# A change to a kernel

A Trainium2 kernel in raw Bass. Each change is traced through the code before it is run; then its result is given, and at the end why.

## The inputs

From the reference program:

~~~python
kernel_name = 'mk_adaln_ffn_d2_seqx_r8_ae1ce8'
~~~

The reference program's inputs, by name, type and shape:

~~~text
x: float32 [64, 32, 512]
cond_128: float32 [64, 128]
fside_S_0: float32 [32]
L0_cond_W0: float32 [128, 128]
L0_cond_b0: float32 [128]
L0_cond_W1: float32 [128, 128]
L0_cond_b1: float32 [128]
L0_cond_W2: float32 [128, 8]
L0_cond_b2: float32 [8]
L0_cond_weight: float32 [8, 32, 32, 1]
L0_cond_bias_k: float32 [8, 32]
L0_ffn_gate_q: int32 [1376, 512]
L0_ffn_gate_scale: float32 [1376]
L0_ffn_gate_A: float32 [512, 32]
L0_ffn_gate_B: float32 [32, 1376]
L0_ffn_up_q: int32 [1376, 512]
L0_ffn_up_scale: float32 [1376]
L0_ffn_up_A: float32 [512, 32]
L0_ffn_up_B: float32 [32, 1376]
L0_ffn_down_q: int32 [512, 1376]
L0_ffn_down_scale: float32 [512]
L0_ffn_down_A: float32 [1376, 32]
L0_ffn_down_B: float32 [32, 512]
L1_cond_weight: float32 [32, 8, 9]
L1_cond_c_weight: float32 [32, 128]
L1_ffn_weight: float32 [512, 512]
~~~

## The kernel

This version passes the check below. Parts that the changes do not touch are left out, as marked.

~~~python
from contextlib import ExitStack
import concourse.bass as bass
from concourse import mybir
F32 = mybir.dt.float32
F32R = mybir.dt.float32r
BF16 = mybir.dt.bfloat16
I32 = mybir.dt.int32
ACT = mybir.ActivationFunctionType
ALU = mybir.AluOpType
AX_X = mybir.AxisListType.X
P = 128
B, S, H = 64, 32, 512
TOKENS = B * S
I = 1376
R = 32
EXPERTS = 8
TAPS, PAD = 9, 4
CONV_GROUPS = 4
Q_ZERO, Q_STEP, LR_SCALE = 7.5, 0.005, 0.02
FP8_MAX, AMAX_MIN = 448.0, 1e-12
HC = H // P
IC = -(-I // P)
GROUPS = TOKENS // P
GB = P // S
TILE = 512
TILES = TOKENS // TILE
TG = TILE // P
PHASES = H // P
SHIFTS = 3
Q = 2 * GB
CG = S // CONV_GROUPS
STEPS = (1,) + (2,) * (GROUPS // 2 - 1) + (1,)
RING = 8
WARM = (5, 4, 1, 7)
XT = 4
CONV_AFTER = (3, 3, 2, 8)
CONV_FROM = tuple(sum(CONV_AFTER[:j]) for j in range(TG))
XMAX, WMAX = PHASES * GROUPS, PHASES * GROUPS + 2
W_SPREAD = 5
W_STEPS = 4
ROUND_SCALE, ROUND_MIN = 2.0 ** 20, 1.5 * 2.0 ** 14
COND_WIDTHS = (B, P, P, EXPERTS, 1, 1, EXPERTS)
COND_AT = tuple(sum(COND_WIDTHS[:n]) for n in range(len(COND_WIDTHS)))
COND_COLS = sum(COND_WIDTHS)
OB = P // S
def width(ic):
    return min(P, I - ic * P)
def build(nc, x, cond_pack, cond_w, bias_k, gate_q, up_q, gate_s, up_s,
          lr_a, gate_b, up_b, down_q, down_s, down_a, down_b, conv_w, ctx_w, fside, ffn_w,
          batch_mask, ident_in, sel_in, turned, out):
    with ExitStack() as ctx:
        def sb(name, shape, dt, stack=ctx):
            return stack.enter_context(nc.sbuf_tensor(name, shape, dt))
        def sem(name):
            return ctx.enter_context(nc.semaphore(name))
        ps = ctx.enter_context(nc.psum_tensor("ps", [P, 8, 512], F32))
        x_nat = sb("x_nat", [P, GROUPS, H], F32)
        conv_wt = sb("conv_wt", [P, SHIFTS, 2, P], F32R)
        ctx_rhs = sb("ctx_rhs", [B, GB, 2, S], F32R)
        ctx_pick = sb("ctx_pick", [B, GROUPS], F32R)
        stage = sb("stage", [P, 2, H], F32R)
        diag = sb("diag", [P, P], F32)
        ident = sb("ident", [P, P], F32)
        ones = sb("ones", [P, P], F32)
        y_buf = sb("y_buf", [P, 2, H], F32)
        small = sb("small", [P, 64], F32)
        amax = sb("amax", [P, WMAX + HC], F32)
        x1_hi = sb("x1_hi", [P, HC, TILE], F32R)
        x1_lo = sb("x1_lo", [P, HC, TILE], F32R)
        down_w = sb("down_w", [P, IC, H], F32R)
        gate_b4 = sb("gate_b4", [P, I], F32R)
# ... lines 72 to 75 left out
        down_sb = sb("down_sb", [P, H], F32)
        agg_b = sb("agg_b", [P, TOKENS], F32)
        mix = sb("mix", [P, GROUPS, P], F32)
        a_buf = sb("a_buf", [P, 2, TILE], F32)
        b_buf = sb("b_buf", [P, 2, TILE], F32)
        sel = sb("sel", [P, 2, P], F32R)
        gate_sc = sb("gate_sc", [P, IC], F32)
        up_sc = sb("up_sc", [P, IC], F32)
        pd_hi = sb("pd_hi", [2 * R, TILE], F32R)
        pd_lo = sb("pd_lo", [2 * R, TILE], F32R)
        t4d = sb("t4d", [P, TILE], F32R)
        phase1 = ExitStack()
        gate_w = sb("gate_w", [P, HC * I], F32R, phase1)
        up_w = sb("up_w", [P, HC * I], F32R, phase1)
        h_hi = sb("h_hi", [P, IC, TILE], F32R, phase1)
        h_lo = sb("h_lo", [P, IC, TILE], F32R, phase1)
        phase1.close()
        early = ExitStack()
        pad_gate = sb("pad_gate", [P, 2 * HC * I], F32, early)
        cond_in_sb = sb("cond_in_sb", [P, COND_COLS], F32, early)
        h0 = sb("h0", [P, B], F32, early)
        h1 = sb("h1", [P, B], F32, early)
        logits = sb("logits", [B, EXPERTS], F32, early)
        probs = sb("probs", [B, EXPERTS], F32, early)
        att = sb("att", [B, EXPERTS], F32, early)
        att_t = sb("att_t", [EXPERTS, B], F32, early)
        stat = sb("stat", [B, 4], F32, early)
        bias_k_sb = sb("bias_k_sb", [EXPERTS, S], F32, early)
        cond_w_sb = sb("cond_w_sb", [EXPERTS, S // OB, P], F32, early)
        att_bias = sb("att_bias", [EXPERTS, B, S], F32, early)
        stage_lr_a = sb("stage_lr_a", [P, HC, 2, R], F32, early)
        stage_sel = sb("stage_sel", [P, 2, P], F32, early)
        stage_conv = sb("stage_conv", [P, SHIFTS, P], F32, early)
        stage_mask = sb("stage_mask", [B, GB + GROUPS], F32, early)
        stage_side = sb("stage_side", [B, S], F32, early)
        stage_ctx_w = sb("stage_ctx_w", [P, S], F32, early)
        used = 4 * (COND_COLS + 2 * B + 3 * EXPERTS + B + 4 + S + S // OB * P + B * S + HC * 2 * R + 2 * P
                    + SHIFTS * P + GB + GROUPS + S + S)
        pad_h = sb("pad_h", [P, (4 * IC * TILE - used) // 4 + 32], F32, early)
        stage_gate_b = sb("stage_gate_b", [P, I], F32, early)
        stage_up_b = sb("stage_up_b", [P, I], F32, early)
        stage_down_b = sb("stage_down_b", [P, H], F32, early)
        stage_down_a = sb("stage_down_a", [P, IC, R], F32, early)
        early.close()
        cond_sb, w0_sb, w1_sb, w2_sb, b0_sb, b1_sb, b2_sb = (
            cond_in_sb[0:rows, COND_AT[n]:COND_AT[n] + COND_WIDTHS[n]]
            for n, rows in enumerate((P, P, P, P, P, P, B)))
        phase2 = ExitStack()
        t_t = sb("t_t", [P, HC, TOKENS], F32, phase2)
        xt_own = [sb(f"xt{n}", [P, Q, P + 2], F32R, phase2) for n in range(2)]
        pad_2 = sb("pad_2", [P, 2 * HC * I - HC * TOKENS - 2 * Q * (P + 2)], F32, phase2)
        v16 = sb("v16", [P, 2, 2 * H], BF16, phase2)
        m16 = sb("m16", [P, 2, 2 * H], BF16, phase2)
        v_plus = sb("v_plus", [P, 2, 2 * H], F32, phase2)
        q_raw = sb("q_raw", [P, 2, 2 * H], BF16, phase2)
        q_fp8 = sb("q_fp8", [P, 2, 2 * H], BF16, phase2)
# ... lines 132 to 134 left out
            t[:].rearrange("p c t -> p (c t)")[:, 0:Q * (P + 2)].rearrange("p (q n) -> p q n", q=Q)
            for t in (x1_hi, x1_lo)]
        conv_part = b_buf
        ffn_f = mix[:].rearrange("p g q -> p (g q)")
        ffn_q = agg_b[:, 0:TOKENS // 2].bitcast(BF16)
        w_abs16 = agg_b[:, TOKENS // 2:TOKENS // 2 + H // 2].bitcast(BF16)
        w_m16 = agg_b[:, TOKENS // 2 + H // 2:TOKENS // 2 + H].bitcast(BF16)
        w_plus = agg_b[:, TOKENS // 2 + H:TOKENS // 2 + 2 * H]
        cond_in = sem("cond_in")
        mixw_in = sem("mixw_in")
        x_in = [sem(f"x_in{t}") for t in range(TILES)]
        lr_in = sem("lr_in")
        lrb_in = sem("lrb_in")
        scale_in = sem("scale_in")
        down_in = sem("down_in")
        conv_in = sem("conv_in")
        q_in = [sem(f"q_in{n}") for n in range(RING)]
        ffn_in = sem("ffn_in")
        out_done = [sem(f"out_done{n}") for n in range(2)]
        const_set = sem("const_set")
        mix_zero = sem("mix_zero")
        h0_mm, h0_act = sem("h0_mm"), sem("h0_act")
        h1_mm, h1_act = sem("h1_mm"), sem("h1_act")
        logit_mm = sem("logit_mm")
        soft = sem("soft")
        exp_done = sem("exp_done")
        att_tr = sem("att_tr")
        att_ready = sem("att_ready")
        mix_mm = sem("mix_mm")
        mix_ready = sem("mix_ready")
        aggb_mm, aggb_ready = sem("aggb_mm"), sem("aggb_ready")
        ctx_mm, ctx_sum, ctx_full = sem("ctx_mm"), sem("ctx_sum"), sem("ctx_full")
        ctx_hi, ctx_ready = sem("ctx_hi"), sem("ctx_ready")
        q_ready = sem("q_ready")
# ... lines 169 to 174 left out
        xs_ready = sem("xs_ready")
        x1_hi_ready, x1_lo_ready = sem("x1_hi_ready"), sem("x1_lo_ready")
        p_mm, p_hi_ready, p_lo_ready = sem("p_mm"), sem("p_hi_ready"), sem("p_lo_ready")
        sel_mm, t4_hi_ready, t4_lo_ready = sem("sel_mm"), sem("t4_hi_ready"), sem("t4_lo_ready")
        q_mm, l_mm = sem("q_mm"), sem("l_mm")
# ... lines 180 to 208 left out
        def slot_width(n):
            kind, ic = slots[n]
            return H if kind == "down" else HC * width(ic)
        def slot(n):
            return x_nat[:, GROUPS - RING + n % RING, 0:slot_width(n)].bitcast(I32)
        def slot_dram(n):
            kind, ic = slots[n]
            a = {"gate": gate_q, "up": up_q, "down": down_q}[kind]
            return a[:, H * ic:H * ic + slot_width(n)]
        def slot_weights(n):
            kind, ic = slots[n]
            w = {"gate": gate_w[:], "up": up_w[:], "down": down_w[:].rearrange("p c n -> p (c n)")}[kind]
            return w[:, H * ic:H * ic + slot_width(n)]
        def bank(ic, n):
            return 4 * (ic % 2) + n
        split_buf = [a_buf[:, 1, :], b_buf[:, 1, :], a_buf[:, 0, :], b_buf[:, 0, :]]
        p_hi, p_lo = h_hi[:, IC - 2, :], h_lo[:, IC - 2, :]
        t4 = [h_hi[:, IC - 1, :], h_lo[:, IC - 1, :]]
        steps = [(sum(STEPS[:n]), k) for n, k in enumerate(STEPS)]
        def by_chunk(ap, k):
            return ap[:, 0:k * H].rearrange("p (c q) -> p c q", c=HC)
        def conv_out(g, part):
            banks = ps[:, 2 * (g % 2):2 * (g % 2) + 2, :].rearrange("p k (b m n) -> p (k b) m n", b=2, m=2)
            return banks[:, :, part, :]
        def plain(ap):
            return ap.bitcast(F32)
        def x_tile(dram, t):
            return dram[t * TILE:(t + 1) * TILE, :].rearrange("(g p) h -> p g h", p=P)
        def spread_mix(copy, q, args):
            for b in range(GB):
                src = ps[q * S:(q + 1) * S, 5, :].rearrange("p (o g b) -> p b g o", g=GROUPS, b=GB)[:, b]
                dst = mix[b * S:(b + 1) * S, :, b * S:(b + 1) * S].rearrange("p g (o q) -> p q g o", q=OB)[:, q]
                last = copy(dst, src, *args)
            return last
        block = ctx.enter_context(nc.Block())
        @block.sync
        def _(sp):
            sp.dma_start(cond_in_sb[:], cond_pack).then_inc(cond_in, 16)
            sp.dma_start(cond_w_sb[:].rearrange("k o p -> k (o p)"), cond_w).then_inc(mixw_in, 16)
            sp.dma_start(bias_k_sb[:], bias_k).then_inc(mixw_in, 16)
            sp.dma_start(ident[:], ident_in).then_inc(lr_in, 16)
            sp.dma_start(stage_sel[:].rearrange("p m q -> p (m q)"), sel_in).then_inc(lr_in, 16)
            sp.dma_start(stage_lr_a[:].rearrange("p c m r -> p (c m r)"), lr_a).then_inc(lr_in, 16)
            sp.dma_start(x_nat[:, 0:TG, :], x_tile(x, 0)).then_inc(x_in[0], 16)
            def load_slot(n):
                if n >= RING:
                    sp.wait_ge(q_ready, n - RING + 1)
                sp.dma_start(slot(n), slot_dram(n)).then_inc(q_in[n % RING], 16)
            for n in range(4):
                load_slot(n)
            sp.dma_start(stage_gate_b[:], gate_b).then_inc(lrb_in, 16)
            sp.dma_start(stage_up_b[:], up_b).then_inc(lrb_in, 16)
            sp.dma_start(gate_sc[:], gate_s).then_inc(scale_in, 16)
            sp.dma_start(up_sc[:], up_s).then_inc(scale_in, 16)
            for n in range(4, RING):
                load_slot(n)
            sp.dma_start(down_sb[:], down_s).then_inc(down_in, 16)
            sp.dma_start(stage_down_a[:].rearrange("p c r -> p (c r)"), down_a).then_inc(down_in, 16)
            sp.dma_start(stage_down_b[:], down_b).then_inc(down_in, 16)
            sp.dma_start(stage_conv[:].rearrange("p s n -> p (s n)"), conv_w).then_inc(conv_in, 16)
            sp.dma_start(stage_mask[:], batch_mask).then_inc(conv_in, 16)
            sp.dma_start(stage_side[:], fside).then_inc(conv_in, 16)
            sp.dma_start(stage_ctx_w[:], ctx_w).then_inc(conv_in, 16)
            for n in range(RING, 2 * IC):
                load_slot(n)
            sp.dma_start(x_nat[:, TG:2 * TG, :], x_tile(x, 1)).then_inc(x_in[1], 16)
            for n in range(2 * IC, 3 * IC):
                load_slot(n)
            sp.wait_ge(q_ready, 3 * IC)
            for t in range(2, TILES):
                sp.dma_start(x_nat[:, t * TG:(t + 1) * TG, :], x_tile(x, t)).then_inc(x_in[t], 16)
            def store(g):
                sp.wait_ge(stage_hi_ready, g + 1)
                sp.wait_ge(stage_lo_ready, g + 1)
                sp.dma_start(turned[g].rearrange("m p h -> p m h"), plain(stage[:])).then_inc(stored, 16)
            def load(g):
                sp.wait_ge(stored, 16 * (g + 1))
                if g < XT:
                    sp.wait_ge(q_mm, 2 * TILES * IC)
                    sp.wait_ge(xt_zero, XT)
                else:
                    sp.wait_ge(conv_mm, g - XT + 1)
                sp.dma_start(plain(xt[g % XT][:, :, 1:P + 1]),
                             turned[g].rearrange("m (b c) (k n) -> (c k) (m b) n", b=GB, n=P)).then_inc(xt_in[g % XT], 16)
            for g in range((TILES - 1) * TG):
                if g == (TILES - 1) * TG - 1:
# ... lines 295 to 299 left out
            for j in range(TG):
                for g in range(CONV_FROM[j] + XT, min(CONV_FROM[j] + CONV_AFTER[j] + XT, GROUPS)):
                    if j == TG - 1 and g == GROUPS - 3:
                        store(GROUPS - 1)
                    load(g)
                if j < TG - 1:
# ... lines 306 to 313 left out
        def _(pe):
            mm = nc.tensor.matmul
            def keep_clock(n):
                for _ in range(n):
                    mm(ps[:, 7, 0:P], ones[:], ones[:], start=True, stop=True)
            pe.wait_ge(const_set, 1)
            keep_clock(WARM[0])
            pe.wait_ge(cond_in, 16)
            mm(ps[:, 0, 0:B], w0_sb, cond_sb, start=True, stop=True).then_inc(h0_mm, 1)
            keep_clock(WARM[1])
            pe.wait_ge(h0_act, 1)
            mm(ps[:, 1, 0:B], w1_sb, h0[:], start=True, stop=True).then_inc(h1_mm, 1)
            keep_clock(WARM[2])
            pe.wait_ge(h1_act, 1)
            mm(ps[0:B, 2, 0:EXPERTS], h1[:], w2_sb, start=True, stop=True).then_inc(logit_mm, 1)
            keep_clock(WARM[3])
            pe.wait_ge(soft, 4)
            pe.wait_ge(lr_in, 3 * 16)
            nc.tensor.transpose(ps[0:EXPERTS, 3, 0:B], att[:], ident[0:B, 0:B]).then_inc(att_tr, 1)
            pe.wait_ge(att_ready, 1)
            pe.wait_ge(mixw_in, 2 * 16)
            for o in range(S // OB):
                last = mm(ps[:, 5, o * B:(o + 1) * B], cond_w_sb[:, o, :], att_t[:], start=True, stop=True)
            last.then_inc(mix_mm, 1)
            def mixed_bias(t):
                mm(ps[:, 4 + t, :], ones[0:EXPERTS, :],
                   att_bias[:].rearrange("k b s -> k (b s)")[:, t * TILE:(t + 1) * TILE],
                   start=True, stop=True).then_inc(aggb_mm, 1)
            pe.wait_ge(att_ready, 2)
            mixed_bias(0)
            def condition(t):
                pe.wait_ge(x_in[t], 16)
                for c in range(HC):
                    for g in range(t * TG, (t + 1) * TG):
                        last = mm(ps[:, c, (g % TG) * P:(g % TG + 1) * P], x_nat[:, g, c * P:(c + 1) * P],
                                  mix[:, g, :], start=True, stop=True)
                    last.then_inc(cond_mm, 1)
                    yield
            def down_repeat(t):
                pe.wait_ge(pd_hi_ready, t + 1)
                pe.wait_ge(pd_lo_ready, t + 1)
                mm(ps[:, 7, :], sel[0:2 * R, 0, :], pd_hi[:], start=True, stop=False)
                mm(ps[:, 7, :], sel[0:2 * R, 0, :], pd_lo[:], start=False, stop=True).then_inc(seld_mm, 1)
            def down_low_rank(t, j):
                if j == 0:
                    pe.wait_ge(t4d_hi_ready, t + 1)
                    pe.wait_ge(t4d_lo_ready, t + 1)
                mm(ps[:, 6 + j % 2, :], t4d[:, j * P:(j + 1) * P], down_b4[:],
                   start=True, stop=True).then_inc(down_l_mm, 1)
            def down(t, j):
                if j == 0:
# ... lines 365 to 369 left out
                for ic in range(IC):
                    k = width(ic)
                    if j == 0:
                        pe.wait_ge(h_lo_ready, t * IC + ic + 1)
                        if t == 0:
                            pe.wait_ge(q_ready, 2 * IC + ic + 1)
                    if j == 1 and ic == 3:
                        down_repeat(t)
                    if j == 1 and ic == 8:
                        down_low_rank(t, 0)
                    for part in (h_hi, h_lo):
                        first, end = ic == 0 and part is h_hi, ic == IC - 1 and part is h_lo
                        if j == 0:
                            low = mm(ps[0:2 * R, 6, :], down_a_w[0:k, ic].rearrange("p m r -> p (m r)"),
# ... lines 384 to 391 left out
            def quantised(t, ic, m):
                if t == 0:
                    pe.wait_ge(q_ready, 2 * ic + m + 1)
                w = (gate_w, up_w)[m]
                k = width(ic)
                for c in range(HC):
                    for part in (x1_hi, x1_lo):
                        last = mm(ps[0:k, bank(ic, 2 * m), :], w[:, H * ic + c * k:H * ic + (c + 1) * k],
                                  part[:, c, :], start=c == 0 and part is x1_hi, stop=c == HC - 1 and part is x1_lo)
                last.then_inc(q_mm, 1)
            def low_rank(t, ic, m):
                w = (gate_b4, up_b4)[m]
                mm(ps[0:width(ic), bank(ic, 2 * m + 1), :], w[:, ic * P:ic * P + width(ic)], t4[m],
                   start=True, stop=True).then_inc(l_mm, 1)
            def spread(diagonal, to, mm_sem):
                pe.wait_ge(diagonal, 1)
                mm(ps[:, to, 0:P], ones[:], diag[:], start=True, stop=True).then_inc(mm_sem, 1)
            def convolve(g):
                pe.wait_ge(xt_in[g % XT], 16 * (g // XT + 1))
# ... lines 411 to 414 left out
                if g >= 2:
                    pe.wait_ge(z_ready, g - 1)
                for b in range(GB):
                    to = ps[:, 2 * (g % 2) + b // 2, :]
                    if b % 2 == 0:
                        mm(to.rearrange("p (q f o) -> p q f o", q=4, f=PHASES),
                           ctx_pick[:, g:g + 1].to_broadcast([B, P]),
                           ctx_rhs[:, b:b + 2].rearrange("b q m o -> b (q m) o").unsqueeze(2)
                           .to_broadcast([B, 4, PHASES, S]), start=True, stop=False)
                    for k in range(SHIFTS):
                        for m in range(2):
                            last = mm(to[:, b % 2 * 2 * P:(b % 2 + 1) * 2 * P], xt[g % XT][:, m * GB + b, k:k + P],
                                      conv_wt[:, k].rearrange("p m n -> p (m n)"), start=False,
                                      stop=b % 2 == 1 and m == 1 and k == SHIFTS - 1)
                last.then_inc(conv_mm, 1)
            pe.wait_ge(mix_ready, 2)
            for _ in condition(0):
                pass
            pe.wait_ge(att_ready, 3)
            for t in range(1, TILES):
                mixed_bias(t)
            pe.wait_ge(conv_in, 4 * 16)
            pe.wait_ge(aggb_ready, 1)
            mm(ps[0:B, 4, 0:S], cond_sb, stage_ctx_w[:], start=True, stop=True).then_inc(ctx_mm, 1)
            pe.wait_ge(aggb_ready, TILES)
            pe.wait_ge(ctx_sum, 1)
            for t in range(TILES):
                if t == 0:
                    pe.wait_ge(lra_ready, 1)
                pe.wait_ge(x1_hi_ready, (t + 1) * HC)
                pe.wait_ge(x1_lo_ready, (t + 1) * HC)
                for c in range(HC):
                    for part in (x1_hi, x1_lo):
                        last = mm(ps[:, bank(0, 1), :], lr_a_w[:, c].rearrange("p m v r -> p (m v r)"),
                                  part[:, c, :], start=c == 0 and part is x1_hi,
                                  stop=c == HC - 1 and part is x1_lo)
                last.then_inc(p_mm, 1)
                quantised(t, 0, 0)
                quantised(t, 0, 1)
                pe.wait_ge(p_hi_ready, t + 1)
                pe.wait_ge(p_lo_ready, t + 1)
                if t > 0:
                    pe.wait_ge(y_ready, t * TG)
                for m in range(2):
                    mm(ps[:, bank(1, 2 * m + 1), :], sel[:, m, :], p_hi, start=True, stop=False)
                    mm(ps[:, bank(1, 2 * m + 1), :], sel[:, m, :], p_lo, start=False, stop=True).then_inc(sel_mm, 1)
                if t == 0:
                    pe.wait_ge(lrb_ready, 2)
                for m in range(2):
                    quantised(t, 1, m)
                    pe.wait_ge(t4_hi_ready, 2 * t + m + 1)
                    pe.wait_ge(t4_lo_ready, 2 * t + m + 1)
                    low_rank(t, 0, m)
                low_rank(t, 1, 0)
                low_rank(t, 1, 1)
                for ic in range(2, IC):
                    for m in range(2):
                        pe.wait_ge((g_ready, u_ready)[m], t * IC + ic - 1)
                        if t == TILES - 1 and ic == W_SPREAD and m == 0:
                            spread(w_diag, bank(ic, 1), w_row_mm)
                        quantised(t, ic, m)
                        if t == TILES - 1 and ic == W_SPREAD and m == 0:
                            pe.wait_ge(w_steps, 1)
                        low_rank(t, ic, m)
                for j in range(TG):
                    down(t, j)
                    if t + 1 < TILES and j == TG - 2:
                        for _ in condition(t + 1):
                            pass
# ... lines 484 to 488 left out
            for n, (g, k) in enumerate(steps):
# ... lines 490 to 492 left out
                for j in range(k):
                    for c in range(HC):
                        last = mm(ps[:, 2 * (n % 2) + j, :], by_chunk(q_fp8[:, n % 2], k)[:, c, j * P:(j + 1) * P],
                                  ffn_q[:, c * H:(c + 1) * H], start=c == 0, stop=c == HC - 1)
                last.then_inc(ffn_mm, 1)
        @block.scalar
        def _(act):
            copy, activation = ACT.Copy, nc.scalar.activation
            act.wait_ge(cond_in, 16)
            act.wait_ge(h0_mm, 1)
# ... lines 503 to 507 left out
            act.wait_ge(lr_in, 3 * 16)
            activation(sel[:], stage_sel[:], copy)
            activation(lr_a_w[:, :, :, 0, :], stage_lr_a[:], copy).then_inc(lra_hi, 1)
            act.wait_ge(mix_mm, 1)
            act.wait_ge(mix_zero, 1)
            for q in range(2, OB):
                last = spread_mix(activation, q, (copy,))
            last.then_inc(mix_ready, 1)
            def split_mixed(t):
                for c in range(HC):
                    act.wait_ge(xs_ready, t * HC + c + 1)
                    activation(x1_hi[:, c, :], split_buf[c], copy).then_inc(x1_hi_ready, 1)
            def keep_bias(t):
                act.wait_ge(aggb_mm, t + 1)
                activation(agg_b[:, t * TILE:(t + 1) * TILE], ps[:, 4 + t, :], copy).then_inc(aggb_ready, 1)
            keep_bias(0)
            act.wait_ge(lrb_in, 2 * 16)
            activation(gate_b4[:], stage_gate_b[:], copy).then_inc(lrb_hi, 1)
            activation(up_b4[:], stage_up_b[:], copy).then_inc(lrb_hi, 1)
            split_mixed(0)
            for t in range(1, TILES):
                keep_bias(t)
            act.wait_ge(down_in, 3 * 16)
            activation(down_a_w[:, :, 0, :], stage_down_a[:], copy).then_inc(down_hi, 1)
            activation(down_b4[:], stage_down_b[:], copy).then_inc(down_hi, 1)
            act.wait_ge(conv_in, 4 * 16)
            activation(conv_wt[:, :, 0, :], stage_conv[:], copy).then_inc(conv_hi, 1)
            activation(ctx_pick[:], stage_mask[:, GB:], copy).then_inc(ctx_ready, 1)
            act.wait_ge(ctx_full, 1)
            activation(ctx_rhs[:, :, 0, :], y_buf[0:B, 1, 0:P].rearrange("b (q o) -> b q o", q=GB),
                       copy).then_inc(ctx_hi, 1)
            def down_high(t):
                act.wait_ge(pd_mm, t + 1)
                activation(pd_hi[:], ps[0:2 * R, 6, :], copy, scale=LR_SCALE).then_inc(pd_hi_ready, 1)
                yield
                act.wait_ge(seld_mm, t + 1)
                activation(t4d[:], ps[:, 7, :], copy).then_inc(t4d_hi_ready, 1)
                yield
            def h_high(t, ic):
                n = t * IC + ic
                act.wait_ge(h_ready, n + 1)
                k = width(ic)
                activation(h_hi[0:k, ic, :], a_buf[0:k, ic % 2, :], copy).then_inc(h_hi_ready, 1)
            def stage_high(g):
                act.wait_ge(x2_ready, g + 1)
                if g > 0:
                    act.wait_ge(stored, 16 * g)
                activation(stage[:, 0, :], x_nat[:, g, :], copy).then_inc(stage_hi_ready, 1)
            def conv_low(g):
                act.wait_ge(conv_mm, g + 1)
                if g == 0:
                    act.wait_ge(h_ready, TILES * IC)
                if g >= 2:
                    act.wait_ge(z_ready, g - 1)
                activation(conv_part[:, g % 2, :].rearrange("p (b n) -> p b n", b=GB), conv_out(g, 1),
                           copy).then_inc(part_out, 1)
            for t in range(TILES):
                act.wait_ge(p_mm, t + 1)
                activation(p_hi, ps[:, bank(0, 1), :], copy, scale=LR_SCALE).then_inc(p_hi_ready, 1)
                if t == 0:
                    act.wait_ge(scale_ready, 2)
                for ic in range(IC):
                    n = t * IC + ic
                    k = width(ic)
                    act.wait_ge(q_mm, 2 * n + 1)
                    if ic >= 2:
                        act.wait_ge(h_lo_ready, n - 1)
                    activation(a_buf[0:k, ic % 2, :], ps[0:k, bank(ic, 0), :], copy,
                               scale=gate_sc[0:k, ic:ic + 1]).then_inc(ag_ready, 1)
                    act.wait_ge(q_mm, 2 * n + 2)
                    activation(b_buf[0:k, ic % 2, :], ps[0:k, bank(ic, 2), :], copy,
                               scale=up_sc[0:k, ic:ic + 1]).then_inc(au_ready, 1)
                    if ic == 0:
                        for m in range(2):
                            act.wait_ge(sel_mm, 2 * t + m + 1)
                            activation(t4[m], ps[:, bank(1, 2 * m + 1), :], copy).then_inc(t4_hi_ready, 1)
                    if ic >= 1:
                        h_high(t, ic - 1)
                    if ic == 3 and t > 0:
                        stage_high(t * TG - 1)
                    act.wait_ge(g_ready, n + 1)
                    activation(a_buf[0:k, ic % 2, :], a_buf[0:k, ic % 2, :], ACT.Silu).then_inc(silu_ready, 1)
                    if t == TILES - 1 and 5 <= ic < 5 + HC:
                        c = ic - 5
                        if c == 0:
                            act.wait_ge(w_steps, 5)
                        else:
                            act.wait_ge(wq_step, (c - 1) * W_STEPS + 1)
                        activation(w_abs16, ffn_f[:, c * H:(c + 1) * H], ACT.Abs,
                                   scale=small[:, 19:20]).then_inc(w_abs, 1)
                h_high(t, IC - 1)
                high = down_high(t)
                next(high)
                for j in range(TG):
                    last_tile = t == TILES - 1
                    if j == 2 and not last_tile:
                        split_mixed(t + 1)
                    if last_tile and j < TG - 1:
                        for n in range(CONV_AFTER[j] if j == 0 else 1):
                            conv_low(CONV_FROM[j] + n)
                    if j == 0:
# ... lines 609 to 615 left out
            for n, (g, k) in enumerate(steps):
                if n >= 2:
                    act.wait_ge(m_ready, n - 1)
                activation(by_chunk(v16[:, n % 2], k), t_t[:, :, g * P:(g + k) * P], ACT.Abs,
                           scale=small[:, 15:16]).then_inc(v_ready, 1)
        @block.gpsimd
        def _(pool):
# ... lines 623 to 629 left out
            def stage_low(g):
                pool.wait_ge(stage_hi_ready, g + 1)
                nc.gpsimd.tensor_tensor(stage[:, 1, :], x_nat[:, g, :], plain(stage[:, 0, :]),
                                        ALU.subtract).then_inc(stage_lo_ready, 1)
            for t in range(TILES):
                for ic in range(IC):
# ... lines 636 to 640 left out
                    if ic == 3 and t > 0:
                        stage_low(t * TG - 1)
                for j in range(TG if t + 1 < TILES else TG - 1):
                    n = t * TG + j
                    pool.wait_ge(y_ready, n + 1)
# ... lines 646 to 658 left out
        def _(dve):
            v = nc.vector
            v.memset(ones[:], 1.0).then_inc(const_set, 1)
            dve.wait_ge(cond_in, 16)
            dve.wait_ge(logit_mm, 1)
            v.tensor_tensor(logits[:], ps[0:B, 2, 0:EXPERTS], b2_sb, ALU.add).then_inc(soft, 1)
            dve.wait_ge(soft, 1)
            v.tensor_reduce(stat[:, 0:1], logits[:], AX_X, ALU.max, negate=True).then_inc(soft, 1)
            dve.wait_ge(exp_done, 1)
            v.reciprocal(stat[:, 2:3], stat[:, 1:2]).then_inc(soft, 1)
            dve.wait_ge(soft, 3)
            v.tensor_scalar(att[:], probs[:], stat[:, 2:3], None, ALU.mult).then_inc(soft, 1)
            dve.wait_ge(att_tr, 1)
            v.tensor_copy(att_t[:], ps[0:EXPERTS, 3, 0:B]).then_inc(att_ready, 1)
            dve.wait_ge(att_ready, 1)
            dve.wait_ge(mixw_in, 2 * 16)
            def expert_bias(b0, b1):
                v.tensor_tensor(att_bias[:, b0:b1], att_t[:, b0:b1].unsqueeze(2).to_broadcast([EXPERTS, b1 - b0, S]),
                                bias_k_sb[:].unsqueeze(1).to_broadcast([EXPERTS, b1 - b0, S]),
                                ALU.mult).then_inc(att_ready, 1)
            expert_bias(0, TILE // S)
            dve.wait_ge(mix_mm, 1)
            dve.wait_ge(mix_zero, 1)
            for q in range(2):
                last = spread_mix(v.tensor_copy, q, ())
            last.then_inc(mix_ready, 1)
            expert_bias(TILE // S, B)
            def convert(n):
                dve.wait_ge(q_in[n % RING], 16 * (n // RING + 1))
                v.tensor_scalar(slot_weights(n), slot(n), Q_ZERO, None, ALU.subtract).then_inc(q_ready, 1)
            def split_mixed(t):
                for c in range(HC):
                    dve.wait_ge(cond_mm, t * HC + c + 1)
                    v.tensor_tensor(split_buf[c], ps[:, c, :], agg_b[:, t * TILE:(t + 1) * TILE],
                                    ALU.add).then_inc(xs_ready, 1)
                    if c > 0:
                        split_low(t, c - 1)
                split_low(t, HC - 1)
            def split_low(t, c):
                dve.wait_ge(x1_hi_ready, t * HC + c + 1)
                v.tensor_tensor(x1_lo[:, c, :], split_buf[c], plain(x1_hi[:, c, :]),
                                ALU.subtract).then_inc(x1_lo_ready, 1)
            dve.wait_ge(lra_hi, 1)
            v.tensor_tensor(lr_a_w[:, :, :, 1, :], stage_lr_a[:], plain(lr_a_w[:, :, :, 0, :]),
                            ALU.subtract).then_inc(lra_ready, 1)
            convert(0)
            convert(1)
            dve.wait_ge(aggb_ready, 1)
            split_mixed(0)
            dve.wait_ge(scale_in, 2 * 16)
            v.tensor_scalar(gate_sc[:], gate_sc[:], Q_STEP, None, ALU.mult).then_inc(scale_ready, 1)
            v.tensor_scalar(up_sc[:], up_sc[:], Q_STEP, None, ALU.mult).then_inc(scale_ready, 1)
            dve.wait_ge(conv_in, 4 * 16)
            dve.wait_ge(ctx_mm, 1)
            v.tensor_tensor(y_buf[0:B, 0, 0:S], ps[0:B, 4, 0:S], stage_side[:], ALU.add).then_inc(ctx_sum, 1)
            dve.wait_ge(ctx_sum, 1)
            v.tensor_tensor(y_buf[0:B, 1, 0:P].rearrange("p (b o) -> p b o", b=GB),
                            y_buf[0:B, 0, 0:S].unsqueeze(1).to_broadcast([B, GB, S]),
                            stage_mask[:, 0:GB].unsqueeze(2).to_broadcast([B, GB, S]), ALU.mult).then_inc(ctx_full, 1)
            convert(2)
            convert(3)
            dve.wait_ge(down_hi, 2)
# ... lines 721 to 726 left out
            dve.wait_ge(conv_hi, 1)
            v.tensor_tensor(conv_wt[:, :, 1, :], stage_conv[:], plain(conv_wt[:, :, 0, :]),
                            ALU.subtract).then_inc(conv_ready, 1)
            dve.wait_ge(ctx_hi, 1)
            v.tensor_tensor(ctx_rhs[:, :, 1, :], y_buf[0:B, 1, 0:P].rearrange("b (q o) -> b q o", q=GB),
                            plain(ctx_rhs[:, :, 0, :]), ALU.subtract).then_inc(ctx_ready, 1)
            def down_scaled(t, j):
                n = t * TG + j
                dve.wait_ge(down_mm, n + 1)
                if n >= 2:
                    dve.wait_ge(x2_ready, n - 1)
                v.tensor_tensor(y_buf[:, j % 2, :], ps[:, 4 + j % 2, :], down_sb[:], ALU.mult).then_inc(yq_ready, 1)
            def down_parts_low(t):
                dve.wait_ge(pd_hi_ready, t + 1)
                v.scalar_tensor_tensor(pd_lo[:], ps[0:2 * R, 6, :], LR_SCALE, plain(pd_hi[:]), ALU.mult,
                                       ALU.subtract).then_inc(pd_lo_ready, 1)
            def down_low(t):
                dve.wait_ge(t4d_hi_ready, t + 1)
                v.tensor_tensor(t4d[64:P, :], ps[64:P, 7, :], plain(t4d[64:P, :]), ALU.subtract).then_inc(
                    t4d_lo_ready, 1)
            def down_sum(t, j):
                n = t * TG + j
                dve.wait_ge(down_l_mm, n + 1)
                dve.wait_ge(yq_ready, n + 1)
                v.tensor_tensor(y_buf[:, j % 2, :], ps[:, 6 + j % 2, :], y_buf[:, j % 2, :],
                                ALU.add).then_inc(y_ready, 1)
            def diagonal(col, largest, done):
                dve.wait_ge(largest, 1)
                v.tensor_scalar(diag[:], ident[:], amax[:, col:col + 1], None, ALU.mult).then_inc(done, 1)
            def scale_from(row_mm, at, to, steps_done):
                largest, inverse = small[:, to:to + 1], small[:, to + 1:to + 2]
                dve.wait_ge(row_mm, 1)
                v.tensor_reduce(largest, ps[:, at, 0:P], AX_X, ALU.max).then_inc(steps_done, 1)
                dve.wait_ge(steps_done, 1)
                v.tensor_scalar(largest, largest, AMAX_MIN, None, ALU.max).then_inc(steps_done, 1)
                dve.wait_ge(steps_done, 2)
                v.reciprocal(inverse, largest).then_inc(steps_done, 1)
                dve.wait_ge(steps_done, 3)
            def weight_max(c):
                dve.wait_ge(ffn_in, 16)
                v.tensor_reduce(amax[:, WMAX + c:WMAX + c + 1], ffn_f[:, c * H:(c + 1) * H], AX_X, ALU.max,
                                apply_absolute_value=True).then_inc(wmax_part, 1)
            def weight_largest():
                dve.wait_ge(wmax_part, HC)
                v.tensor_reduce(amax[:, XMAX + 1:XMAX + 2], amax[:, WMAX:WMAX + HC], AX_X, ALU.max).then_inc(wmax, 1)
                diagonal(XMAX + 1, wmax, w_diag)
            def weight_scale():
                scale_from(w_row_mm, bank(W_SPREAD, 1), 4, w_steps)
                v.tensor_scalar(small[:, 18:19], small[:, 5:6], FP8_MAX, None, ALU.mult).then_inc(w_steps, 1)
                v.tensor_scalar(small[:, 19:20], small[:, 5:6], FP8_MAX, ROUND_SCALE, ALU.mult,
                                ALU.mult).then_inc(w_steps, 1)
                dve.wait_ge(w_steps, 5)
            def round_weight(n):
                c = n // W_STEPS
                w, scale = ffn_f[:, c * H:(c + 1) * H], small[:, 18:19]
                if n > 0:
                    dve.wait_ge(wq_step, n)
                if n % W_STEPS == 0:
                    dve.wait_ge(w_abs, c + 1)
                (lambda: v.tensor_scalar(w_m16, w_abs16, ROUND_MIN, None, ALU.max),
                 lambda: v.scalar_tensor_tensor(w_plus, w, scale, w_m16, ALU.mult, ALU.add),
                 lambda: v.tensor_tensor(w_m16, w_plus, w_m16, ALU.subtract),
                 lambda: v.tensor_scalar(ffn_q[:, c * H:(c + 1) * H], w_m16, FP8_MAX, -FP8_MAX, ALU.min,
                                         ALU.max))[n % W_STEPS]().then_inc(wq_step, 1)
            def conv_sum(g):
                dve.wait_ge(part_out, g + 1)
                if g == 0:
                    dve.wait_ge(q_mm, 2 * TILES * IC)
                v.tensor_tensor(t_t[:, :, g * P:(g + 1) * P].rearrange("p f (b o) -> p b f o", b=GB),
                                conv_out(g, 0).rearrange("p b (f o) -> p b f o", f=PHASES),
                                conv_part[:, g % 2, :].rearrange("p (b f o) -> p b f o", b=GB, f=PHASES),
                                ALU.add).then_inc(z_ready, 1)
                dve.wait_ge(z_ready, g + 1)
                v.tensor_reduce(amax[:, PHASES * g:PHASES * (g + 1)], t_t[:, :, g * P:(g + 1) * P], AX_X, ALU.max,
                                apply_absolute_value=True).then_inc(amax_ready, 1)
            for t in range(TILES):
                dve.wait_ge(p_hi_ready, t + 1)
                v.scalar_tensor_tensor(p_lo, ps[:, bank(0, 1), :], LR_SCALE, plain(p_hi), ALU.mult,
                                       ALU.subtract).then_inc(p_lo_ready, 1)
# ... lines 806 to 809 left out
                for ic in range(IC):
# ... lines 811 to 820 left out
                    dve.wait_ge(l_mm, 2 * n + 1)
                    v.tensor_tensor(a, ps[0:k, bank(ic, 1), :], a, ALU.add).then_inc(g_ready, 1)
                    dve.wait_ge(au_ready, n + 1)
                    dve.wait_ge(l_mm, 2 * n + 2)
                    v.tensor_tensor(b, ps[0:k, bank(ic, 3), :], b, ALU.add).then_inc(u_ready, 1)
                    dve.wait_ge(silu_ready, n + 1)
                    dve.wait_ge(u_ready, n + 1)
# ... lines 828 to 867 left out
            for g in range(CONV_FROM[-1], GROUPS):
                conv_sum(g)
            dve.wait_ge(amax_ready, GROUPS)
            v.tensor_reduce(amax[:, XMAX:XMAX + 1], amax[:, 0:XMAX], AX_X, ALU.max).then_inc(xmax, 1)
            diagonal(XMAX, xmax, x_diag)
# ... lines 873 to 880 left out
            def subtract(n, k):
                dve.wait_ge(v_plus_ready, n + 1)
                v.tensor_tensor(q_raw[:, n % 2, 0:k * H], v_plus[:, n % 2, 0:k * H], m16[:, n % 2, 0:k * H],
                                ALU.subtract).then_inc(q_own_ready, 1)
            def wait_subtracted(n):
                own = steps[n][1] == 1
                dve.wait_ge(q_own_ready if own else q_raw_ready,
                            sum((k == 1) == own for _, k in steps[:n + 1]))
            def clip(n, k):
                wait_subtracted(n)
                if n >= 2:
                    dve.wait_ge(ffn_mm, n - 1)
                v.tensor_scalar(q_fp8[:, n % 2, 0:k * H], q_raw[:, n % 2, 0:k * H], FP8_MAX, -FP8_MAX,
                                ALU.min, ALU.max).then_inc(q_fp8_ready, 1)
            def output(n, g, k):
                if n == 0:
                    dve.wait_ge(x_scale_ready, 4)
                dve.wait_ge(ffn_mm, n + 1)
                if n >= 2:
                    dve.wait_ge(out_done[n % 2], 16 * (n // 2))
                banks = ps[:, 2 * (n % 2):2 * (n % 2) + k, :].rearrange("p k h -> p (k h)")
                v.scalar_tensor_tensor(o_buf[:, n % 2, 0:k * H], banks, small[:, 17:18],
                                       x_nat[:, g:g + k, :].rearrange("p k h -> p (k h)"),
                                       ALU.mult, ALU.add).then_inc(o_ready, 1)
# ... lines 905 to 925 left out
def kernel(x, cond_128, fside_S_0, L0_cond_W0, L0_cond_b0, L0_cond_W1, L0_cond_b1, L0_cond_W2, L0_cond_b2,
# ... lines 927 to 934 left out
    def chunked(w):
        w = a(w).T[order].reshape(HC, P, I)
        return np.concatenate([w[:, :, ic * P:ic * P + width(ic)].transpose(1, 0, 2).reshape(P, -1)
                               for ic in range(IC)], axis=1)
    def by_chunk(w):
        w = a(w)
        w = np.concatenate([w, np.zeros((IC * P - I,) + w.shape[1:], w.dtype)])
        return w.reshape(IC, P, -1).transpose(1, 0, 2).reshape(P, -1)
    def broadcast(w, n):
        return np.broadcast_to(a(w)[None, :], (n, len(w)))
# ... lines 945 to 964 left out
    arrays = {
# ... lines 966 to 969 left out
        "lr_a": lr_a.reshape(P, -1), "gate_b": np.tile(a(L0_ffn_gate_B), (4, 1)),
        "up_b": np.tile(a(L0_ffn_up_B), (4, 1)),
        "down_q": by_chunk(a(L0_ffn_down_q)[order].T), "down_s": broadcast(a(L0_ffn_down_scale)[order], P),
        "down_a": by_chunk(L0_ffn_down_A), "down_b": np.tile(a(L0_ffn_down_B)[:, order], (4, 1)),
# ... lines 974 to 980 left out
    aps = [nc.dram_tensor(k, v.shape, mybir.dt.from_np(v.dtype), kind="ExternalInput").ap()
           for k, v in arrays.items()]
    out = nc.dram_tensor("out", (TOKENS, H), F32, kind="ExternalOutput").ap()
    turned = nc.dram_tensor("turned", (GROUPS, 2, P, H), F32, kind="Internal").ap()
# ... lines 985 to 990 left out
~~~

## The check

Each version is built for the chip and then run in the instruction-level simulator with its race detector on. The run must end, and the outputs must be finite and agree with the reference within bounds. A version can fail by a data race, a semaphore race, a deadlock, NaN or inf, wrong values, a read of memory that it has not written, or a refusal by the build. The simulator fills memory that was never written with NaN and refuses most reads of bytes that still belong to an earlier tile.

## Change 1, to the kernel above

~~~diff
--- before.py
+++ after.py
@@ -32,6 +32,7 @@
 STEPS = (1,) + (2,) * (GROUPS // 2 - 1) + (1,)
 RING = 8
 WARM = (5, 4, 1, 7)
+BIAS_BANK = (4, 5, 7, 6)
 XT = 4
 CONV_AFTER = (3, 3, 2, 8)
 CONV_FROM = tuple(sum(CONV_AFTER[:j]) for j in range(TG))
@@ -144,7 +145,7 @@
         mixw_in = sem("mixw_in")
         x_in = [sem(f"x_in{t}") for t in range(TILES)]
         lr_in = sem("lr_in")
-        lrb_in = sem("lrb_in")
+        lrb_in = [sem(f"lrb_in{m}") for m in range(2)]
         scale_in = sem("scale_in")
         down_in = sem("down_in")
         conv_in = sem("conv_in")
@@ -254,10 +255,12 @@
                 if n >= RING:
                     sp.wait_ge(q_ready, n - RING + 1)
                 sp.dma_start(slot(n), slot_dram(n)).then_inc(q_in[n % RING], 16)
-            for n in range(4):
+            sp.dma_start(stage_gate_b[:], gate_b).then_inc(lrb_in[0], 16)
+            for n in range(2):
                 load_slot(n)
-            sp.dma_start(stage_gate_b[:], gate_b).then_inc(lrb_in, 16)
-            sp.dma_start(stage_up_b[:], up_b).then_inc(lrb_in, 16)
+            sp.dma_start(stage_up_b[:], up_b).then_inc(lrb_in[1], 16)
+            for n in range(2, 4):
+                load_slot(n)
             sp.dma_start(gate_sc[:], gate_s).then_inc(scale_in, 16)
             sp.dma_start(up_sc[:], up_s).then_inc(scale_in, 16)
             for n in range(4, RING):
@@ -336,7 +339,7 @@
                 last = mm(ps[:, 5, o * B:(o + 1) * B], cond_w_sb[:, o, :], att_t[:], start=True, stop=True)
             last.then_inc(mix_mm, 1)
             def mixed_bias(t):
-                mm(ps[:, 4 + t, :], ones[0:EXPERTS, :],
+                mm(ps[:, BIAS_BANK[t], :], ones[0:EXPERTS, :],
                    att_bias[:].rearrange("k b s -> k (b s)")[:, t * TILE:(t + 1) * TILE],
                    start=True, stop=True).then_inc(aggb_mm, 1)
             pe.wait_ge(att_ready, 2)
@@ -430,20 +433,20 @@
             pe.wait_ge(mix_ready, 2)
             for _ in condition(0):
                 pass
-            pe.wait_ge(att_ready, 3)
-            for t in range(1, TILES):
-                mixed_bias(t)
-            pe.wait_ge(conv_in, 4 * 16)
-            pe.wait_ge(aggb_ready, 1)
-            mm(ps[0:B, 4, 0:S], cond_sb, stage_ctx_w[:], start=True, stop=True).then_inc(ctx_mm, 1)
-            pe.wait_ge(aggb_ready, TILES)
-            pe.wait_ge(ctx_sum, 1)
+            def biases_and_context():
+                pe.wait_ge(att_ready, 3)
+                for t in range(1, TILES):
+                    mixed_bias(t)
+                pe.wait_ge(conv_in, 4 * 16)
+                pe.wait_ge(aggb_ready, 1)
+                mm(ps[0:B, 4, 0:S], cond_sb, stage_ctx_w[:], start=True, stop=True).then_inc(ctx_mm, 1)
+                pe.wait_ge(aggb_ready, 3)
             for t in range(TILES):
                 if t == 0:
                     pe.wait_ge(lra_ready, 1)
-                pe.wait_ge(x1_hi_ready, (t + 1) * HC)
-                pe.wait_ge(x1_lo_ready, (t + 1) * HC)
                 for c in range(HC):
+                    pe.wait_ge(x1_hi_ready, t * HC + c + 1)
+                    pe.wait_ge(x1_lo_ready, t * HC + c + 1)
                     for part in (x1_hi, x1_lo):
                         last = mm(ps[:, bank(0, 1), :], lr_a_w[:, c].rearrange("p m v r -> p (m v r)"),
                                   part[:, c, :], start=c == 0 and part is x1_hi,
@@ -451,6 +454,8 @@
                 last.then_inc(p_mm, 1)
                 quantised(t, 0, 0)
                 quantised(t, 0, 1)
+                if t == 0:
+                    biases_and_context()
                 pe.wait_ge(p_hi_ready, t + 1)
                 pe.wait_ge(p_lo_ready, t + 1)
                 if t > 0:
@@ -461,6 +466,10 @@
                 if t == 0:
                     pe.wait_ge(lrb_ready, 2)
                 for m in range(2):
+                    if t == 0 and m == 0:
+                        pe.wait_ge(ctx_sum, 1)
+                    if t == 0 and m == 1:
+                        pe.wait_ge(aggb_ready, TILES)
                     quantised(t, 1, m)
                     pe.wait_ge(t4_hi_ready, 2 * t + m + 1)
                     pe.wait_ge(t4_lo_ready, 2 * t + m + 1)
@@ -519,12 +528,15 @@
                     activation(x1_hi[:, c, :], split_buf[c], copy).then_inc(x1_hi_ready, 1)
             def keep_bias(t):
                 act.wait_ge(aggb_mm, t + 1)
-                activation(agg_b[:, t * TILE:(t + 1) * TILE], ps[:, 4 + t, :], copy).then_inc(aggb_ready, 1)
+                activation(agg_b[:, t * TILE:(t + 1) * TILE], ps[:, BIAS_BANK[t], :], copy).then_inc(aggb_ready, 1)
             keep_bias(0)
-            act.wait_ge(lrb_in, 2 * 16)
+            act.wait_ge(lrb_in[0], 16)
             activation(gate_b4[:], stage_gate_b[:], copy).then_inc(lrb_hi, 1)
+            split_mixed(0)
+            act.wait_ge(lrb_in[1], 16)
             activation(up_b4[:], stage_up_b[:], copy).then_inc(lrb_hi, 1)
-            split_mixed(0)
+            act.wait_ge(p_mm, 1)
+            activation(p_hi, ps[:, bank(0, 1), :], copy, scale=LR_SCALE).then_inc(p_hi_ready, 1)
             for t in range(1, TILES):
                 keep_bias(t)
             act.wait_ge(down_in, 3 * 16)
@@ -562,9 +574,10 @@
                 activation(conv_part[:, g % 2, :].rearrange("p (b n) -> p b n", b=GB), conv_out(g, 1),
                            copy).then_inc(part_out, 1)
             for t in range(TILES):
-                act.wait_ge(p_mm, t + 1)
-                activation(p_hi, ps[:, bank(0, 1), :], copy, scale=LR_SCALE).then_inc(p_hi_ready, 1)
-                if t == 0:
+                if t > 0:
+                    act.wait_ge(p_mm, t + 1)
+                    activation(p_hi, ps[:, bank(0, 1), :], copy, scale=LR_SCALE).then_inc(p_hi_ready, 1)
+                else:
                     act.wait_ge(scale_ready, 2)
                 for ic in range(IC):
                     n = t * IC + ic
@@ -682,7 +695,6 @@
             for q in range(2):
                 last = spread_mix(v.tensor_copy, q, ())
             last.then_inc(mix_ready, 1)
-            expert_bias(TILE // S, B)
             def convert(n):
                 dve.wait_ge(q_in[n % RING], 16 * (n // RING + 1))
                 v.tensor_scalar(slot_weights(n), slot(n), Q_ZERO, None, ALU.subtract).then_inc(q_ready, 1)
@@ -705,6 +717,7 @@
             convert(1)
             dve.wait_ge(aggb_ready, 1)
             split_mixed(0)
+            expert_bias(TILE // S, B)
             dve.wait_ge(scale_in, 2 * 16)
             v.tensor_scalar(gate_sc[:], gate_sc[:], Q_STEP, None, ALU.mult).then_inc(scale_ready, 1)
             v.tensor_scalar(up_sc[:], up_sc[:], Q_STEP, None, ALU.mult).then_inc(scale_ready, 1)
~~~

### Trace

1. The diff, hunk by hunk:
- `BIAS_BANK = (4, 5, 7, 6)`: tiles 2 and 3 of the bias swap PSUM banks.
- `lrb_in` becomes two semaphores.
- SP: `stage_gate_b` goes before slot 0, `stage_up_b` after slot 1, then slots 2 and 3.
- PE `mixed_bias`: bank `BIAS_BANK[t]`.
- PE: `mixed_bias(1..3)` and the context matmul move into `biases_and_context()`, which ends at `aggb_ready` 3. The x1 waits become per chunk.
- PE: that function is called after `quantised(0, 0, 1)`. The `ctx_sum` and `aggb_ready` TILES waits move before `quantised(0, 1, m)`.
- ACT: `keep_bias` bank, order of `gate_b4`, `split_mixed(0)`, `up_b4`. The first `p_hi` write moves ahead of `keep_bias(1..3)` and all later prologue work.
- ACT loop: `p_hi` only for t > 0; t = 0 keeps `scale_ready`.
- DVE: `expert_bias(TILE // S, B)` moves after `split_mixed(0)`.

2. Bias loads. `stage_gate_b` increments `lrb_in[0]` to 16 and ACT waits for 16; `stage_up_b` does the same on `lrb_in[1]`. Each semaphore has one DMA in flight, so each 16 means landed data, as the Trainium skill's DMA page states. Slots 0 to 3 use `q_in[0..3]`, each at 16 for its first use. No earlier access to the stage buffers is displaced. This closes.

3. Bias banks. Bank 4 holds bias 0, bank 5 bias 1, bank 7 bias 2, bank 6 bias 3. Bank 5 earlier holds the `mix_mm` result, read by `spread_mix`; PE waits `mix_ready` 2 before `condition(0)`. Bank 7 earlier holds only PE's own warm-up writes. The context matmul writes bank 4 after `pe.wait_ge(aggb_ready, 1)`, so ACT has read bias 0. `sel_mm` writes `bank(1, 1)` = 5 and `bank(1, 3)` = 7, after `aggb_ready` 3, meaning biases 0, 1, 2 are out. `quantised(0, 1, 0)` writes bank 4 after `ctx_sum` 1, and `quantised(0, 1, 1)` writes bank 6 after `aggb_ready` 4. The permutation matches the waits.

4. Per-chunk x1 waits. Does the first low-rank matmul overwrite bank 1 while DVE still reads `ps[:, 1, :]` in `split_mixed`? At c = 0 PE needs `x1_hi_ready` 1 and `x1_lo_ready` 1. DVE issues add c = 0, add c = 1, then `split_low(t, 0)`, whose completion gives `x1_lo_ready` 1. The VectorE queue is strict FIFO by the skill's PSUM page, and the add of chunk 1 lies before that subtraction. Chunks 2 and 3 read banks 2 and 3, not bank 1. `quantised(t, 0, 0)` in bank 0 and `quantised(t, 0, 1)` in bank 2 follow the waits for count t * 4 + 4. At t = 1 the counts are 5 to 8, at t = 3 they are 13 to 16; each agrees with the increments. No bank conflict follows here.

5. Progress. PE reaches `biases_and_context()` after q_ready 2, supplied by `convert(0)` and `convert(1)`. `att_ready` 3 comes from `expert_bias`, which DVE now reaches after `split_mixed(0)`. That needs `cond_mm` 4 and ACT's x1_hi copies; ACT needs `lrb_in[0]` before them. DVE then waits `conv_in` 64 and `ctx_mm`. SP issues the four conv loads before any slot n >= RING, so no `q_ready` wait stands before them. PE gives `ctx_mm` after `aggb_ready` 1. ACT waits `p_mm` 1, given before the biases, then serves `keep_bias(1..3)`. DVE then runs `convert(2)`, `convert(3)`, which `quantised(0, 1, m)` needs. No cycle appears in the printed lines.

6. The moved `p_hi` write needs a memory check: `p_hi = h_hi[:, IC - 2, :]`, and `early` is opened after `phase1.close()`, so both start at one base. `pad_gate` has 2 * HC * I fp32 elements, exactly `gate_w` plus `up_w`, each 22016 bytes per partition. So `cond_in_sb` begins where `h_hi` begins. IC = 11, one chunk is 2048 bytes, and `p_hi` covers bytes 18432 to 20480 of `h_hi`.

7. Early buffers in bytes from that base:
- `cond_in_sb` 1352; `h0`, `h1` end at 1864.
- `logits`, `probs`, `att` end at 1960; `att_t` 2216; `stat` 2232; `bias_k_sb` 2360.
- `cond_w_sb` ends at 6456; `att_bias` 14648.
- `stage_lr_a` 15672; `stage_sel` 16696; `stage_conv` 18232.
- `stage_mask` 18312; `stage_side` 18440; `stage_ctx_w` 18568.

The sum agrees with `used` = 4 * 4642 = 18568. So `stage_ctx_w` at 18440 to 18568 lies inside `p_hi`, and the last 8 bytes of `stage_side` do too. Rounding of small buffers to 32 bytes would move these upwards by some tens of bytes, staying inside `p_hi`.

8. Who touches those bytes? SP writes `stage_ctx_w` with `conv_in`. PE reads it in `mm(ps[0:B, 4, 0:S], cond_sb, stage_ctx_w[:], ...)`. DVE reads `stage_side` in the add that gives `ctx_sum`. ACT writes `p_hi`.

Before the change, PE passed `conv_in` 64, issued the context matmul and waited `ctx_sum` 1, all before the low-rank matmuls that give `p_mm`. ACT's wait on `p_mm` 1 therefore ordered `p_hi` after the load and both reads.

9. After the change, ACT's waits before the first `p_hi` write are `lrb_in[1]` 16 and `p_mm` 1. PE gives `p_mm` before `quantised(0, 0, 0)`, `quantised(0, 0, 1)` and `biases_and_context()`. Does anything else order them? ACT's `act.wait_ge(conv_in, 4 * 16)` comes after `keep_bias(3)`, later than the write. The `x1` chain depends on `cond_mm` and `aggb_ready`, not on `conv_in`. In the other direction, the context matmul waits `att_ready` 3, `conv_in` 64 and `aggb_ready` 1; the last is `keep_bias(0)`, before `p_hi`. So ACT's write is unordered with the PE read, and also with the SP load of `stage_ctx_w`. Either the context matmul reads low-rank values in place of weights, or the load lands over `p_hi`. The `stage_side` bytes have the same gap.

10. Other overlays, briefly. `att_bias` at 6456 to 14648 overlaps chunks 3 to 7 of `h_hi`; those are written by `h_high` only after later gate work, and PE has already passed the biases. `p_lo` is in `h_lo` at 18432, while the `h_lo` stage buffers start 128 bytes in and end at 14592 (2 * 5504 + 2048 + 1408 + 128). `t4` starts at 20480, above 18568. Of the `early` buffers, `gate_w`, `up_w` overlay only `pad_gate`. These close.

11. Weighing: banks, counts and progress close. The early `p_hi` write lost its order against the load and read of `stage_ctx_w`, on every schedule, since no wait joins them. Wrong values could result too, but the race detector should meet the unordered accesses first. The forecast is a data race in SBUF at the overlay of `p_hi` and `stage_ctx_w`.

Verdict before the run: it fails with a data race (chance of passing: 4 in 100).

### Result

The version failed with a data race.

~~~text
RaceCondition: Single-core race (core 0)
WRITE(h_hi) without proper synchronization with prior op WRITE(stage_side) that updates conv_in to 48, but this WRITE only waited on conv_in >= 0. The prior op is SDMA packets on HWDGE queue of SP (qSPDynamicHW) engines 0,1,2,3,4,5,6,7,8,9,10,11,12,13,14,15 (#24 on engine 0).
Prior Instruction I-76 :  SP DMACopy out=[dt.float32@stage_side_set:[[32, 64], [1, 32]]] in=[dt.float32@in_fside_set:[[32, 64], [1, 32]]] queue=qSPDynamicHW mode=Copy oob_is_err=True cce_op=AluOpType.bypass single_packet=False ant_dge_precooked=False  update:S[conv_in]+=16
Current Instruction I-2489 : ACT Activation wait:S[p_mm]>=1 out=[dt.float32r@h_hi_set+4608:[[5632, 128], [1, 512]]] in=[dt.float32@ps_set+512:[[4096, 128], [1, 512]], 0, 0.02, 0] func=ActivationFunctionType.Copy  update:S[p_hi_ready]++1
~~~

## Trying a fix

Steps 7 to 9 found it: ACT's `p_hi` write, `h_hi` at element 4608, waits only `p_mm` 1, not `conv_in` 48, SP's `stage_side` load. The repair must keep `stage_side` and `stage_ctx_w` off `p_hi`; placing them behind `pad_h` keeps the early write.

~~~diff
--- before.py
+++ after.py
@@ -109,9 +109,9 @@
         stage_conv = sb("stage_conv", [P, SHIFTS, P], F32, early)
         stage_mask = sb("stage_mask", [B, GB + GROUPS], F32, early)
-        stage_side = sb("stage_side", [B, S], F32, early)
-        stage_ctx_w = sb("stage_ctx_w", [P, S], F32, early)
         used = 4 * (COND_COLS + 2 * B + 3 * EXPERTS + B + 4 + S + S // OB * P + B * S + HC * 2 * R + 2 * P
                     + SHIFTS * P + GB + GROUPS + S + S)
         pad_h = sb("pad_h", [P, (4 * IC * TILE - used) // 4 + 32], F32, early)
+        stage_side = sb("stage_side", [B, S], F32, early)
+        stage_ctx_w = sb("stage_ctx_w", [P, S], F32, early)
         stage_gate_b = sb("stage_gate_b", [P, I], F32, early)
         stage_up_b = sb("stage_up_b", [P, I], F32, early)
~~~

`stage_mask` now ends near byte 18312, or 18368 with rounding, below 18432. Behind `pad_h` the two buffers lie near byte 22464, over the end of `t4[0]` and the start of `h_lo`. ACT writes `t4[0]` only after `conv_in` 64, `ctx_full` 1 and `sel_mm` 1, which order the loads and both reads. `stage_gate_b` keeps its address and the total stays. The remaining risk is a second race that the first one hid. Chance of passing: 86 in 100.

The patched version passed the check.

The run confirms that moving `stage_side` and `stage_ctx_w` off `p_hi` ends the race and that no second one was hidden; the patched version was not run on a chip. It cures the fault with no wait added and nothing of the change given up. The try's "must" is too strict: an ACT wait for `ctx_sum` 1 before the first `p_hi` write would also order it after the loads and both reads, at the price of a later write (inferred, not run). The forecast orders writes to `t4[0]` only; `stage_ctx_w` lies over the start of `h_lo`, whose writer is in left-out lines, so that order rests on the passing run.

## Why change 1 failed

The deciding rule is in the code: `early` reuses the space after `phase1.close()`, so two names can share bytes, and then a wait has to join their users. Before the change PE passed `conv_in` 64 and `ctx_sum` 1 ahead of the matmuls that give `p_mm`, so that one count covered the loads and their readers.

A chip would be harmed too: the Trainium skill's architecture page says engines synchronise only through semaphores. ACT may write right after `p_mm`, while PE still has 16 matmuls of `quantised` and the biases before reading `stage_ctx_w`; wrong context values are likely (not run).

The trace in hindsight. The forecast was right, and the cause too. Steps 7 to 9 decided it; the 18568 total, the 18432 start and the 8 shared bytes of `stage_side` recount correctly without rounding. Step 9 is false in "ACT's waits before the first `p_hi` write are `lrb_in[1]` 16 and `p_mm` 1": `cond_in`, `h0_mm`, `h1_mm`, `soft`, `lr_in`, `mix_mm`, `mix_zero`, `aggb_mm`, `lrb_in[0]` and `xs_ready` waits also precede it. None depends on `conv_in`, so the finding stands. Step 7's rounding was a guess about the allocator, and step 10's "only after later gate work" leans partly on left-out lines. The patched version keeps the bank permutation and the per-chunk waits of steps 3 and 4, so the check accepts those together. The `stage_ctx_w` pair was never reported by itself; the same patch moves it away.

To carry over. When a change moves a write of a buffer earlier, or moves a use of bytes it may share or a wait that ordered the two, compute which differently named buffers share its bytes. Then check that the waits before the write, taken together, still follow the loads and last reads of those buffers.
